# A change to a kernel

A Trainium2 kernel in raw Bass. Each change is traced through the code before it is run; then its result is given, and at the end why.

## The inputs

The reference program's inputs, by name, type and shape:

~~~text
L0_attn_hidden_states: float32 [1, 1024, 512]
L0_attn_in_proj_w: float32 [18560, 512]
L0_attn_conv_w: float32 [10240, 1, 4]
L0_attn_conv_b: float32 [10240]
L0_attn_dt_bias: float32 [128]
L0_attn_A_log: float32 [128]
L0_attn_D: float32 [128]
L0_attn_norm_weight: float32 [8192]
L0_attn_out_proj_w: float32 [512, 8192]
L0_ffn_W_base: float32 [512, 512]
L0_ffn_b_base: float32 [512]
L0_ffn_W_router: float32 [8, 512]
L0_ffn_A_stack: float32 [8, 16, 512]
L0_ffn_B_stack: float32 [8, 512, 16]
~~~

## The kernel

This version passes the check below. Parts that the changes do not touch are left out, as marked.

~~~python
from contextlib import ExitStack
import concourse.bass as bass
from concourse import mybir
ALU = mybir.AluOpType
ACT = mybir.ActivationFunctionType
AX = mybir.AxisListType.X
F32 = mybir.dt.float32
F32R = mybir.dt.float32r
BF16 = mybir.dt.bfloat16
P = 128
T = 1024
D = 512
KD = D // P
H = 128
HP = 64
G = 8
CH = 128
NC = T // CH
HALF = 512
CPH = HALF // CH
NT = H // 2
NE, RANK = 8, 16
SCALING = 32.0 / RANK
EPS = 1e-5
STEP_FLOOR = -120.0
GRID_MAGIC = 1.5 * 2.0 ** 14
MASKED = -30000.0
NPART = 3
ROWS = NPART * (1 + CPH)
def program(nc, x, w_tiles, w_bc, w_dt, prm, prm_bc, dt_bias, a_log, norm_w, w2, w_base, w_ra, w_lora_b, b_base, out):
    pos_parts = nc.dram_tensor("pos_parts", (H, 2 * NPART, T), BF16, kind="Internal").ap()
    neg_parts = nc.dram_tensor("neg_parts", (H, 2, 2 * NPART, HALF), BF16, kind="Internal").ap()
    decay_chunk = nc.dram_tensor("decay_chunk", (H, NC), F32, kind="Internal").ap()
    gated = nc.dram_tensor("gated", (NT, P, T), F32, kind="Internal").ap()
    ffn_gate = nc.dram_tensor("ffn_gate", (NC, P, D), F32, kind="Internal").ap()
    with ExitStack() as ctx:
        bank = [ctx.enter_context(nc.psum_tensor(f"bank{i}", [P, 512], F32)) for i in range(8)]
        def keep(name, shape, dt):
            return ctx.enter_context(nc.sbuf_tensor(name, shape, dt))
# ... lines 40 to 43 left out
        ident = keep("ident", [P, P], F32)
# ... lines 45 to 50 left out
def setup_block(nc, bank, xt_hi, xt_lo, dt_tok, decay_tok, ident, x, w_dt, dt_bias, a_log, w_base, w_ra,
                w_lora_b, b_base, pos_parts, neg_parts, decay_chunk, ffn_gate):
    RA = NE + NE * RANK
    with ExitStack() as ctx:
        def sb(name, shape, dt):
            return ctx.enter_context(nc.sbuf_tensor(name, shape, dt))
        def sem(name):
            return ctx.enter_context(nc.semaphore(name))
# ... lines 59 to 90 left out
        base = sb("base", [P, NC, D], F32)
# ... lines 92 to 95 left out
        first = sb("first", [P, NC, NE], F32)
# ... lines 97 to 130 left out
        V_Z = 2 * NC + 1 + 1 + 2
        V_W = V_Z + 1
        V_TAIL = V_W + 6 + 5 + 2 + 10 + 3 + 3
        V_LOGIT = V_TAIL + 2
        with nc.Block() as block:
# ... lines 136 to 158 left out
            def _(pool):
                pool.memset(ident[:], 0.0).then_inc(ident_made, 1)
                pool.wait_ge(ident_made, 1)
                pool.affine_select(out=ident[:], in_=ident[:], compare_op=ALU.not_equal, fill=1.0, base=0,
                                   pattern=[[-1, P]], channel_multiplier=1).then_inc(ident_made, 1)
                for buf, n in ((reset, CH), (reset8, NE)):
                    pool.memset(buf[:], 1.0).then_inc(resets_made, 1)
                pool.wait_ge(resets_made, 2)
                for buf in (reset, reset8):
                    pool.memset(buf[:, :, 0:1], 0.0).then_inc(resets_made, 1)
                for n, (s, hi, lo) in enumerate(((wdt_s, wdt_hi, wdt_lo), (wra_s, wra_hi, wra_lo), (wb_s, wb_hi, wb_lo))):
                    pool.wait_ge(wsplit_hi, n + 1)
                    pool.tensor_tensor(lo[:], s[:], hi[:].bitcast(F32), ALU.subtract).then_inc(wsplit_lo, 1)
# ... lines 172 to 316 left out
            def _(pe):
# ... lines 318 to 365 left out
                for t in range(NC):
                    if t >= 4:
                        pe.wait_ge(lora_added, t - 3)
                    pe.matmul(bank[t % 4][:], hmix_t[:, t * P:(t + 1) * P], lora_b[:], start=True, stop=True).then_inc(lora_psum, 1)
def for_each_tile(eng, start_group, tile):
    def group(j, last):
        start_group(j, last)
        with eng.Fori(0, G // 2 - 1) as g2:
            for par in range(2):
                tile(j, g2 * 2 + par, par, j * 8 + g2 * 2 + par, True, True, False)
        for par in range(2):
            g = G - 2 + par
            tile(j, g, par, j * 8 + g, not (last and par), not last, bool(par) and not last)
    with eng.Fori(0, G - 1) as j:
        group(j, False)
    group(G - 1, True)
def scan_block(nc, bank, xt_hi, xt_lo, dt_tok, decay_tok, ident, sumsq, w_tiles, w_bc, prm, prm_bc,
               pos_parts, neg_parts, decay_chunk, gated):
    with ExitStack() as ctx:
        def sb(name, shape, dt):
            return ctx.enter_context(nc.sbuf_tensor(name, shape, dt))
        def sem(name):
            return ctx.enter_context(nc.semaphore(name))
        proj, turn, expo, yoff, ydiag = bank[0:2], bank[2:4], bank[4:6], bank[6], bank[7]
# ... lines 390 to 392 left out
        g_t = sb("g_t", [P, T], F32)
        b_t = sb("b_t", [P, T], F32)
        w_s = sb("w_s", [P, KD, 2, P], F32)
        w_hi = [sb(f"w_hi{i}", [P, KD, 2, P], F32R) for i in range(2)]
        w_lo = [sb(f"w_lo{i}", [P, KD, 2, P], F32R) for i in range(2)]
        wbc_s = sb("wbc_s", [P, KD, 2, P], F32)
        wbc_hi = sb("wbc_hi", [P, KD, 2, P], F32R)
        wbc_lo = sb("wbc_lo", [P, KD, 2, P], F32R)
        prm_s = [sb(f"prm_s{i}", [P, 8], F32) for i in range(2)]
        prmbc_s = sb("prmbc_s", [P, 2, 8], F32)
        PAD = 3
        pre = [sb(f"pre{i}", [P, PAD + T], F32) for i in range(2)]
        conv = sb("conv", [P, T], F32)
        hs_t = [sb(f"hs_t{i}", [P, T], F32) for i in range(2)]
        sgate = [sb(f"sgate{i}", [P, T], F32) for i in range(2)]
        x_dt = sb("x_dt", [P, NC, 2, HP], F32)
        x_dec = sb("x_dec", [P, NC, 2, HP], F32)
        decay = [[sb(f"decay{h}{u}", [P, HALF], F32) for u in range(2)] for h in range(2)]
        state = sb("state", [P, NC, P], F32)
        from_start = sb("from_start", [P, T], F32)
        y = sb("y", [P, T], F32)
        sq = sb("sq", [P, T], F32)
        exp_r = [sb(f"exp_r{i}", [P, 2, T], BF16) for i in range(2)]
        exp_l = [sb(f"exp_l{i}", [P, 4, P], BF16) for i in range(2)]
        own_r = [sb(f"own_r{i}", [P, T], BF16) for i in range(2)]
        dec_s = [sb(f"dec_s{i}", [P, 2, NC], F32) for i in range(2)]
        sel = sb("sel", [P, 2, HP], BF16)
        ident_b = sb("ident_b", [P, P], BF16)
        causal = sb("causal", [P, CPH, CH], BF16)
        w_in = sem("w_in")
        wbc_in = sem("wbc_in")
        prm_in = sem("prm_in")
        rows_in = sem("rows_in")
        gated_out = sem("gated_out")
        consts = sem("scan_consts")
# ... lines 428 to 434 left out
        conv_step = sem("conv_step")
        silu_done = sem("silu_done")
        gate_done = sem("gate_done")
        bc_turned = sem("bc_turned")
        bc_copied = sem("bc_copied")
        c_moved = sem("c_moved")
        turned = sem("turned")
        x_done = sem("x_done")
        xdec_done = sem("xdec_done")
        expo_done = sem("expo_done")
        exp_done = sem("exp_done")
        mix_done = sem("mix_done")
        state_psum = sem("state_psum")
        state_step = sem("state_step")
        ydiag_done = sem("ydiag_done")
        yoff_done = sem("yoff_done")
        y_step = sem("y_step")
        sq_done = sem("sq_done")
        sumsq_done = sem("sumsq_done")
        HS = slice(0, HALF), slice(HALF, T)
        STATE_STEPS = 1 + 2 * (NC - 2)
        def conv_base(j, g):
            return j * 80 + g * 8 + 24
        def proj_base(j, g):
            return j * 36 + g * 4 + 8
        START = 1
        rings = (y_step, yoff_done, state_psum, sumsq_done, ydiag_done, xdec_done, exp_done, gated_out, state_step)
        with nc.Block() as block:
            @block.sync
            def _(sp):
# ... lines 465 to 475 left out
                sp.dma_start(w_s[:], w_tiles[0]).then_inc(w_in, 16)
                sp.dma_start(prm_s[0][:], prm[0]).then_inc(prm_in, 16)
                sp.dma_start(wbc_s[:], w_bc[0]).then_inc(wbc_in, 16)
                sp.dma_start(prmbc_s[:], prm_bc[0]).then_inc(wbc_in, 16)
                sp.wait_ge(consts, 16)
                load_rows(0, 0)
                sp.wait_ge(w_lo_done, 1)
                sp.dma_start(w_s[:], w_tiles[1]).then_inc(w_in, 16)
                def start_group(j, last):
                    if not last:
                        sp.wait_ge(wbc_lo_done, j + 1)
                        sp.wait_ge(conv_step, j * 80 + 24)
                        sp.dma_start(wbc_s[:], w_bc[j + 1]).then_inc(wbc_in, 16)
                        sp.dma_start(prmbc_s[:], prm_bc[j + 1]).then_inc(wbc_in, 16)
                def tile(j, g, par, q, has_next, has_second, makes_group):
                    if has_second:
                        sp.wait_ge(w_lo_done, q + 2)
                        sp.dma_start(w_s[:], w_tiles[q + 2]).then_inc(w_in, 16)
                    if has_next:
                        sp.wait_ge(y_step, START + q * 8)
                        sp.wait_ge(rows_in, q * 96 + 96)
                        sp.dma_start(prm_s[1 - par][:], prm[q + 1]).then_inc(prm_in, 16)
                        load_rows(q + 1, 1 - par)
                    sp.wait_ge(y_step, START + q * 8 + 8)
                    sp.dma_start(gated[q], y[:]).then_inc(gated_out, 16)
                for_each_tile(sp, start_group, tile)
                sp.wait_ge(gated_out, START + NT * 16)
            @block.gpsimd
            def _(pool):
                for ring in rings:
                    pool.sem_inc(ring, START)
                for i in range(2):
                    pool.memset(exp_r[i][:], 0.0).then_inc(consts, 1)
                    pool.memset(exp_l[i][:], 1.0).then_inc(consts, 1)
                    pool.memset(own_r[i][:], 0.0).then_inc(consts, 1)
                pool.memset(sel[:], 1.0).then_inc(consts, 1)
                pool.memset(causal[:], 0.0).then_inc(consts, 1)
                pool.wait_ge(consts, 8)
                for i in range(2):
                    v4 = exp_r[i][:].rearrange("r h (u c t) -> r (h u) c t", u=2, c=CPH)
                    n = 0
                    for part in range(2):
                        for a in range(NPART):
# ... lines 519 to 523 left out
                            n += 1
                            ins.then_inc(exp_const if n < 6 else consts, 1)
                pool.affine_select(out=sel[:, 0, :], in_=sel[:, 0, :], compare_op=ALU.is_ge, fill=0.0,
                                   base=2 * NPART - 1, pattern=[[0, HP]], channel_multiplier=-1).then_inc(consts, 1)
                pool.affine_select(out=sel[:, 1, :], in_=sel[:, 1, :], compare_op=ALU.is_ge, fill=0.0,
                                   base=-2 * NPART, pattern=[[0, HP]], channel_multiplier=1).then_inc(consts, 1)
                pool.affine_select(out=causal[:], in_=causal[:], compare_op=ALU.is_ge, fill=MASKED, base=0,
                                   pattern=[[0, CPH], [1, CH]], channel_multiplier=-1).then_inc(consts, 1)
                pool.tensor_copy(ident_b[:], ident[:]).then_inc(consts, 1)
                pool.memset(pre[0][:, 0:PAD], 0.0).then_inc(consts, 1)
                pool.memset(pre[1][:, 0:PAD], 0.0).then_inc(consts, 1)
                pool.memset(y[:], 0.0).then_inc(consts, 1)
                pool.memset(sumsq[:], 0.0).then_inc(consts, 1)
                def split_low(n, buf):
                    pool.wait_ge(w_hi_done, n)
                    pool.tensor_tensor(w_lo[buf][:], w_s[:], w_hi[buf][:].bitcast(F32), ALU.subtract).then_inc(w_lo_done, 1)
                def split_low_bc(n):
                    pool.wait_ge(wbc_hi_done, n)
                    pool.tensor_tensor(wbc_lo[:], wbc_s[:], wbc_hi[:].bitcast(F32), ALU.subtract).then_inc(wbc_lo_done, 1)
                def add_squares(n, slot):
                    for u in range(2):
                        pool.wait_ge(sq_done, n + u + 1)
                        dst = sumsq[:, slot, HS[u]]
                        pool.tensor_tensor(dst, dst, sq[:, HS[u]], ALU.add).then_inc(sumsq_done, 1)
                split_low(1, 0)
                split_low_bc(1)
                split_low(2, 1)
                pool.wait_ge(consts, 18)
                def start_group(j, last):
                    pass
                def tile(j, g, par, q, has_next, has_second, makes_group):
                    for u in range(2):
                        pool.wait_ge(x_done, q * 2 + u + 1)
                        pool.wait_ge(state_psum, START + q * 2)
                        pool.tensor_tensor(x_dec[:, CPH * u:CPH * (u + 1)], x_dt[:, CPH * u:CPH * (u + 1)],
                                           decay_tok[:, CPH * u:CPH * (u + 1), bass.ds(q * 2, 2)].unsqueeze(3)
                                           .to_broadcast([P, CPH, 2, HP]), ALU.mult).then_inc(xdec_done, 1)
                    if makes_group:
                        split_low_bc(j + 2)
                    if has_second:
                        pool.wait_ge(proj_done, proj_base(j, g))
                        split_low(q + 3, par)
                    pool.wait_ge(sumsq_done, START + q * 2)
                    add_squares(q * 2, g)
                for_each_tile(pool, start_group, tile)
                pool.wait_ge(sumsq_done, START + NT * 2)
                add_squares(NT * 2, 0)
            @block.scalar
            def _(act):
                def split_high(n, buf):
                    act.wait_ge(w_in, n * 16)
                    act.activation(w_hi[buf][:], w_s[:], ACT.Copy).then_inc(w_hi_done, 1)
                def split_high_bc(n):
                    act.wait_ge(wbc_in, n * 32)
                    act.activation(wbc_hi[:], wbc_s[:], ACT.Copy).then_inc(wbc_hi_done, 1)
                def evacuate(n, u, dst):
                    act.wait_ge(proj_done, n + 1)
                    act.activation(dst[:, PAD + u * HALF:PAD + (u + 1) * HALF], proj[u][:], ACT.Copy).then_inc(proj_free, 1)
                def silu_conv(n, u, dst):
                    act.wait_ge(conv_step, n + 7 + u)
                    act.activation(dst[:, HS[u]], conv[:, HS[u]], ACT.Silu).then_inc(silu_done, 1)
                def silu_gate(n, u, dst):
                    act.wait_ge(proj_done, n + 1)
                    act.activation(dst[:, HS[u]], proj[u][:], ACT.Silu).then_inc(proj_free, 1)
                def squares(q2):
                    for u in range(2):
                        act.wait_ge(sumsq_done, START + q2)
                        act.activation(sq[:, HS[u]], y[:, HS[u]], ACT.Square).then_inc(sq_done, 1)
                def make_bc(j):
                    act.wait_ge(conv_step, j * 80 + 8)
                    for i in range(2):
                        for u in range(2):
                            evacuate(j * 36 + 4 + 2 * i + u, u, pre[i])
                    act.wait_ge(bc_copied, j * 4)
                    act.wait_ge(c_moved, j)
                    for i, dst in enumerate((b_t, c_next)):
                        for u in range(2):
                            silu_conv(j * 80 + 8 + 8 * i, u, dst)
                split_high(1, 0)
                split_high_bc(1)
                act.wait_ge(consts, 18)
                for u in range(2):
                    evacuate(u, u, pre[0])
                for u in range(2):
                    silu_gate(2 + u, u, sgate[0])
                for u in range(2):
                    silu_conv(0, u, hs_t[0])
                split_high(2, 1)
                make_bc(0)
                def start_group(j, last):
                    act.wait_ge(silu_done, j * 20 + 6)
                    act.wait_ge(yoff_done, START + j * 16)
                    act.activation(c_t[:], c_next[:], ACT.Copy).then_inc(c_moved, 1)
                def tile(j, g, par, q, has_next, has_second, makes_group):
                    act.wait_ge(ydiag_done, START + q * 2)
                    for u in range(2):
                        for h in range(2):
                            act.wait_ge(expo_done, q * 6 + 2 * u + h + 1)
                            act.activation(decay[h][u][:], expo[h][:], ACT.Exp).then_inc(exp_done, 1)
                        if has_next:
                            if u == 0:
                                act.wait_ge(conv_step, conv_base(j, g))
                            evacuate(proj_base(j, g) + u, u, pre[0])
                    act.wait_ge(y_step, START + q * 8)
                    for u in range(2):
                        act.wait_ge(expo_done, q * 6 + 5 + u)
                        act.activation(from_start[:, HS[u]], expo[u][:], ACT.Exp).then_inc(exp_done, 1)
                    if makes_group:
                        split_high_bc(j + 2)
                    if has_next:
                        silu_gate(proj_base(j, g) + 2, 0, sgate[1 - par])
                    squares(q * 2)
                    if has_second:
                        act.wait_ge(proj_done, proj_base(j, g))
                        split_high(q + 3, par)
                    if has_next:
                        for u in range(2):
                            silu_conv(conv_base(j, g), u, hs_t[1 - par])
                        silu_gate(proj_base(j, g) + 3, 1, sgate[1 - par])
                    if makes_group:
                        make_bc(j + 1)
                for_each_tile(act, start_group, tile)
                act.wait_ge(y_step, START + NT * 8)
                squares(NT * 2)
            @block.vector
            def _(dve):
                def convolve(n, src, taps, ready, earlier_silu):
                    for s in range(4):
                        for u in range(2):
                            out = conv[:, HS[u]]
                            tap = 3 - s
                            inp = src[:, u * HALF + tap:u * HALF + tap + HALF]
                            if s == 0:
                                dve.wait_ge(proj_free, ready + u)
                                if earlier_silu is not None:
                                    dve.wait_ge(silu_done, earlier_silu + u)
                                ins = dve.tensor_scalar(out, inp, taps[:, 3:4], taps[:, 4:5], ALU.mult, ALU.add)
                            else:
                                dve.wait_ge(conv_step, n + 2 * (s - 1) + u + 1)
                                ins = dve.scalar_tensor_tensor(out=out, in0=inp, scalar=taps[:, tap:tap + 1], in1=out,
                                                               op0=ALU.mult, op1=ALU.add)
                            ins.then_inc(conv_step, 1)
                def scale_by_dt(q, u):
                    dve.wait_ge(turned, q * 2 + u + 1)
                    dve.tensor_tensor(x_dt[:, CPH * u:CPH * (u + 1)],
                                      turn[u][:].rearrange("s (c h p) -> s c h p", c=CPH, h=2),
                                      dt_tok[:, CPH * u:CPH * (u + 1), bass.ds(q * 2, 2)].unsqueeze(3)
                                      .to_broadcast([P, CPH, 2, HP]), ALU.mult).then_inc(x_done, 1)
# ... lines 672 to 685 left out
                def finish(q, par, u):
                    cols = HS[u]
                    b = q * 8 + 4 * u
                    first = CH if u == 0 else 0
                    at = slice(u * HALF + first, (u + 1) * HALF)
                    if u == 0:
                        dve.wait_ge(sq_done, q * 2 + 2)
                        dve.wait_ge(gated_out, START + q * 16)
                    dve.wait_ge(ydiag_done, START + q * 2 + u + 1)
                    dve.scalar_tensor_tensor(out=y[:, cols], in0=hs_t[par][:, cols], scalar=prm_s[par][:, 5:6],
                                             in1=ydiag[:], op0=ALU.mult, op1=ALU.add).then_inc(y_step, 1)
                    dve.wait_ge(yoff_done, START + q * 2 + u + 1)
                    dve.wait_ge(exp_done, START + q * 6 + 5 + u)
                    dve.tensor_tensor(from_start[:, at], from_start[:, at], yoff[:, first:], ALU.mult).then_inc(y_step, 1)
                    dve.wait_ge(y_step, START + b + 2)
                    dve.tensor_tensor(y[:, at], y[:, at], from_start[:, at], ALU.add).then_inc(y_step, 1)
                    dve.wait_ge(y_step, START + b + 3)
                    dve.tensor_tensor(y[:, cols], y[:, cols], sgate[par][:, cols], ALU.mult).then_inc(y_step, 1)
                dve.wait_ge(consts, 18)
                dve.wait_ge(prm_in, 16)
                def convolve_bc(j):
                    dve.wait_ge(wbc_in, j * 32 + 32)
                    for i in range(2):
                        convolve(j * 80 + 8 + 8 * i, pre[i], prmbc_s[:, i, :], j * 36 + 5 + 2 * i, j * 20 + 1 + 2 * i)
                convolve(0, pre[0], prm_s[0], 1, None)
                convolve_bc(0)
                def start_group(j, last):
                    for u in range(2):
                        dve.wait_ge(bc_turned, j * 4 + u + 1)
                        dve.tensor_copy(b_tok[:, CPH * u:CPH * (u + 1), :].rearrange("t c n -> t (c n)"),
                                        turn[u][:]).then_inc(bc_copied, 1)
                    for u in range(2):
                        dve.wait_ge(bc_turned, j * 4 + u + 3)
                        dve.tensor_copy(g_t[:, HS[u]], turn[u][:]).then_inc(bc_copied, 1)
                def tile(j, g, par, q, has_next, has_second, makes_group):
                    dve.wait_ge(bc_copied, j * 4 + 4)
                    dve.wait_ge(xdec_done, START + q * 2)
                    for u in range(2):
                        scale_by_dt(q, u)
                    for u in range(2):
                        for h in range(2):
                            dve.wait_ge(exp_done, START + q * 6 + 2 * u + h + 1)
                            dve.tensor_tensor(decay[h][u][:], decay[h][u][:], g_t[:, HS[u]],
                                              ALU.mult).then_inc(mix_done, 1)
                    if has_next:
                        dve.wait_ge(prm_in, q * 16 + 32)
                        convolve(conv_base(j, g), pre[0], prm_s[1 - par], proj_base(j, g) + 1, j * 20 + g * 2 + 5)
                    dve.wait_ge(rows_in, q * 96 + 96)
                    chain_states(q, par, 0, NC - 1)
                    for u in range(2):
                        finish(q, par, u)
                    if makes_group:
                        convolve_bc(j + 1)
                for_each_tile(dve, start_group, tile)
            @block.tensor
            def _(pe):
                def project(n, side, u, hi, lo):
                    if not (isinstance(n, int) and n < 2):
                        pe.wait_ge(proj_free, n - 1)
                    terms = [(w, xx, k) for w, xx in ((hi, xt_hi), (lo, xt_hi), (hi, xt_lo)) for k in range(KD)]
                    for i, (w, xx, k) in enumerate(terms):
                        mm = pe.matmul(proj[u][:], w[:, k, side, :], xx[:, k, HS[u]], start=(i == 0), stop=(i == len(terms) - 1))
                    mm.then_inc(proj_done, 1)
                def turn_tile(src, u):
                    for i in range(CPH):
                        c = CPH * u + i
                        mm = pe.transpose(turn[u][:, i * P:(i + 1) * P], src[:, c * CH:(c + 1) * CH], ident[:])
                    return mm
                def exponents(q, par, h, u):
                    pe.matmul(expo[h][:], ident_b[:], causal[:].rearrange("s c l -> s (c l)"), start=True, stop=False)
                    pe.matmul(expo[h][:], exp_l[par][:, 2 * h + u, :], exp_r[par][:, h, HS[u]], start=False,
                              stop=True).then_inc(expo_done, 1)
                def new_states(q, u):
                    pe.wait_ge(xdec_done, START + q * 2 + u + 1)
                    for i in range(min(CPH, NC - 1 - CPH * u)):
                        c = CPH * u + i
                        mm = pe.matmul(turn[u][:, i * P:(i + 1) * P], b_tok[:, c, :],
                                       x_dec[:, c].rearrange("t h p -> t (h p)"), start=True, stop=True)
                    mm.then_inc(state_psum, 1)
                def in_chunk(q, u):
                    pe.wait_ge(y_step, START + q * 8 + u)
                    for h in range(2):
                        pe.wait_ge(mix_done, q * 4 + 2 * u + h + 1)
                        for i in range(CPH):
                            c = CPH * u + i
                            mm = pe.matmul(ydiag[h * HP:(h + 1) * HP, i * CH:(i + 1) * CH], x_dt[:, c, h, :],
                                           decay[h][u][:, i * CH:(i + 1) * CH], start=True, stop=True)
                    mm.then_inc(ydiag_done, 1)
                def off_chunk(q, u):
                    if u:
                        pe.wait_ge(y_step, START + q * 8 + 2)
                    for i in range(CPH):
                        c = CPH * u + i
                        if c == 0:
                            continue
                        pe.wait_ge(state_step, START + q * STATE_STEPS + (1 if c == 1 else 2 * c - 1))
                        mm = pe.matmul(yoff[:, i * CH:(i + 1) * CH], state[:, c, :], c_t[:, c * CH:(c + 1) * CH],
                                       start=True, stop=True)
                    mm.then_inc(yoff_done, 1)
                def project_bc(j):
                    pe.wait_ge(wbc_lo_done, j + 1)
                    for n, (side, u) in enumerate(((0, 0), (0, 1), (1, 0), (1, 1))):
                        project(j * 36 + 4 + n, side, u, wbc_hi, wbc_lo)
                pe.wait_ge(w_lo_done, 1)
                for n, (side, u) in enumerate(((0, 0), (0, 1), (1, 0), (1, 1))):
                    project(n, side, u, w_hi[0], w_lo[0])
                project_bc(0)
                pe.wait_ge(consts, 18)
                def start_group(j, last):
                    pe.wait_ge(state_step, START + j * 8 * STATE_STEPS)
                    for u in range(2):
                        pe.wait_ge(silu_done, j * 20 + 3 + u)
                        turn_tile(b_t, u).then_inc(bc_turned, 1)
                    for u in range(2):
                        pe.wait_ge(silu_done, j * 20 + 5 + u)
                        pe.wait_ge(bc_copied, j * 4 + u + 1)
                        for i in range(CPH):
                            c = CPH * u + i
                            cols = slice(c * CH, (c + 1) * CH)
                            mm = pe.matmul(turn[u][:, i * P:(i + 1) * P], b_t[:, cols], c_next[:, cols], start=True, stop=True)
                        mm.then_inc(bc_turned, 1)
                def tile(j, g, par, q, has_next, has_second, makes_group):
                    def project_next(side, u):
                        if has_next:
                            project(proj_base(j, g) + 2 * side + u, side, u, w_hi[1 - par], w_lo[1 - par])
                    for h in range(2):
                        pe.wait_ge(rows_in, q * 96 + 96)
                        pe.wait_ge(exp_done, START + q * 6)
                        exponents(q, par, h, 0)
                    pe.wait_ge(bc_copied, j * 4 + 4)
                    pe.wait_ge(state_step, START + q * STATE_STEPS)
                    for u in range(2):
                        pe.wait_ge(silu_done, j * 20 + g * 2 + 5 + u)
                        turn_tile(hs_t[par], u).then_inc(turned, 1)
                    if has_next:
                        pe.wait_ge(w_lo_done, q + 2)
                    project_next(0, 0)
                    for h in range(2):
                        pe.wait_ge(exp_done, START + q * 6 + 1 + h)
                        exponents(q, par, h, 1)
                    project_next(0, 1)
                    for u in range(2):
                        pe.wait_ge(exp_done, START + q * 6 + 3 + u)
                        pe.matmul(expo[u][:], sel[:].rearrange("r h p -> r (h p)"), own_r[par][:, HS[u]],
                                  start=True, stop=True).then_inc(expo_done, 1)
                    pe.wait_ge(x_done, q * 2 + 2)
                    new_states(q, 0)
                    project_next(1, 0)
                    new_states(q, 1)
                    in_chunk(q, 0)
                    pe.wait_ge(c_moved, j + 1)
                    off_chunk(q, 0)
                    project_next(1, 1)
                    in_chunk(q, 1)
                    off_chunk(q, 1)
                    if makes_group:
                        project_bc(j + 1)
                for_each_tile(pe, start_group, tile)
def output_block(nc, bank, sumsq, norm_w, w2, gated, ffn_gate, x, out):
    with ExitStack() as ctx:
        def sb(name, shape, dt):
            return ctx.enter_context(nc.sbuf_tensor(name, shape, dt))
        def sem(name):
            return ctx.enter_context(nc.semaphore(name))
# ... lines 850 to 901 left out
            def _(pool):
                pool.memset(ones[:], 1.0).then_inc(c0, 1)
                pool.memset(zero_b[:], 0.0).then_inc(c0, 1)
                pool.memset(eps_col[:], EPS).then_inc(c0, 1)
                with pool.Fori(0, NT // 2) as q2:
                    for par in range(2):
                        q = q2 * 2 + par
                        pool.wait_ge(w2hi_done, q + 1)
                        pool.tensor_tensor(w2_lo[par][:], w2_s[par][:], w2_hi[par][:].bitcast(F32),
                                           ALU.subtract).then_inc(w2lo_done, 1)
            @block.scalar
            def _(act):
                act.wait_ge(c0, 3)
                for n in range(2 * G):
                    act.wait_ge(ssq_done, n + 1)
                    act.activation(rms[:, n // 2, (n % 2) * HALF:(n % 2 + 1) * HALF], bank[n % 8][:], ACT.Sqrt,
                                   bias=eps_col[:], scale=1.0 / T).then_inc(root_done, 1)
                def high_parts(q, q2, par):
                    act.wait_ge(w2_in[par], q2 * 16 + 16)
                    act.activation(w2_hi[par][:], w2_s[par][:], ACT.Copy).then_inc(w2hi_done, 1)
                    act.wait_ge(normed, q + 1)
                    act.activation(yn_hi[par][:], yq[par][:], ACT.Copy).then_inc(yhi_done, 1)
                for q in range(2):
                    high_parts(q, 0, q)
                with act.Fori(1, NT // 2) as q2:
                    for par in range(2):
                        q = q2 * 2 + par
                        act.wait_ge(tile_done, q - 1)
                        high_parts(q, q2, par)
# ... lines 931 to 980 left out
def kernel(**inputs):
# ... lines 982 to 989 left out
    def stationary(rows):
        return rows.reshape(-1, P, KD, P).transpose(0, 3, 2, 1)
    def packs(first, second):
        return np.stack([stationary(first), stationary(second)], axis=3)
# ... lines 994 to 1028 left out
    aps = [nc.dram_tensor(f"in_{k}", v.shape, mybir.dt.from_np(v.dtype), kind="ExternalInput").ap() for k, v in arrays.items()]
    out = nc.dram_tensor("out_0", (NC, P, D), F32, kind="ExternalOutput").ap()
# ... lines 1031 to 1034 left out
~~~

## The check

Each version is built for the chip and then run in the instruction-level simulator with its race detector on. The run must end, and the outputs must be finite and agree with the reference within bounds. A version can fail by a data race, a semaphore race, a deadlock, NaN or inf, wrong values, a read of memory that it has not written, or a refusal by the build. The simulator fills memory that was never written with NaN and refuses most reads of bytes that still belong to an earlier tile. The race detector takes semaphore waits and drains, with what follows from them, as order. Queue order serves between TensorE's matmuls and transposes, except in the row-tile case below; on another engine it does not order a compute instruction's write after an earlier compute instruction's read, whatever the distance. It also counts as data races, when nothing orders them, two engines on one PSUM bank and 32-partition quadrant, reads included; two matmuls from different row tiles of one tiling mode into one bank and quadrant; and two Pool instructions in which different Q7 cores both read or both write the same 16 partitions, the cores being counted from each operand's start partition. A wait on an engine's compute instruction covers its earlier compute instructions. Most reads of SBUF or PSUM bytes last written under another tensor's name are refused, padding included.

## Change 1, to the kernel above

~~~diff
--- before.py
+++ after.py
@@ -24,7 +24,6 @@
 EPS = 1e-5
 STEP_FLOOR = -120.0
 GRID_MAGIC = 1.5 * 2.0 ** 14
-MASKED = -30000.0
 NPART = 3
 ROWS = NPART * (1 + CPH)
 def program(nc, x, w_tiles, w_bc, w_dt, prm, prm_bc, dt_bias, a_log, norm_w, w2, w_base, w_ra, w_lora_b, b_base, out):
@@ -372,10 +371,10 @@
         start_group(j, last)
         with eng.Fori(0, G // 2 - 1) as g2:
             for par in range(2):
-                tile(j, g2 * 2 + par, par, j * 8 + g2 * 2 + par, True, True, False)
+                tile(j, g2 * 2 + par, par, j * 8 + g2 * 2 + par, True, True, False, False)
         for par in range(2):
             g = G - 2 + par
-            tile(j, g, par, j * 8 + g, not (last and par), not last, bool(par) and not last)
+            tile(j, g, par, j * 8 + g, not (last and par), not last, not par and not last, bool(par) and not last)
     with eng.Fori(0, G - 1) as j:
         group(j, False)
     group(G - 1, True)
@@ -417,8 +416,7 @@
         own_r = [sb(f"own_r{i}", [P, T], BF16) for i in range(2)]
         dec_s = [sb(f"dec_s{i}", [P, 2, NC], F32) for i in range(2)]
         sel = sb("sel", [P, 2, HP], BF16)
-        ident_b = sb("ident_b", [P, P], BF16)
-        causal = sb("causal", [P, CPH, CH], BF16)
+        causal = sb("causal", [P, CPH, CH], F32)
         w_in = sem("w_in")
         wbc_in = sem("wbc_in")
         prm_in = sem("prm_in")
@@ -442,6 +440,7 @@
         x_done = sem("x_done")
         xdec_done = sem("xdec_done")
         expo_done = sem("expo_done")
+        expo_free = sem("expo_free")
         exp_done = sem("exp_done")
         mix_done = sem("mix_done")
         state_psum = sem("state_psum")
@@ -452,13 +451,16 @@
         sq_done = sem("sq_done")
         sumsq_done = sem("sumsq_done")
         HS = slice(0, HALF), slice(HALF, T)
+        LAST = G - 1
         STATE_STEPS = 1 + 2 * (NC - 2)
+        def proj_base(j, g):
+            return j * 36 + g * 4 + (12 if isinstance(g, int) and g == LAST else 8)
         def conv_base(j, g):
-            return j * 80 + g * 8 + 24
-        def proj_base(j, g):
-            return j * 36 + g * 4 + 8
+            return j * 80 + g * 8 + (40 if isinstance(g, int) and g == LAST else 24)
+        def silu_base(j, g):
+            return j * 20 + g * 2 + (10 if isinstance(g, int) and g == LAST else 6)
         START = 1
-        rings = (y_step, yoff_done, state_psum, sumsq_done, ydiag_done, xdec_done, exp_done, gated_out, state_step)
+        rings = (y_step, yoff_done, state_psum, sumsq_done, ydiag_done, xdec_done, exp_done, expo_free, gated_out, state_step)
         with nc.Block() as block:
             @block.sync
             def _(sp):
@@ -477,17 +479,17 @@
                 sp.dma_start(prm_s[0][:], prm[0]).then_inc(prm_in, 16)
                 sp.dma_start(wbc_s[:], w_bc[0]).then_inc(wbc_in, 16)
                 sp.dma_start(prmbc_s[:], prm_bc[0]).then_inc(wbc_in, 16)
-                sp.wait_ge(consts, 16)
+                sp.wait_ge(consts, 15)
                 load_rows(0, 0)
                 sp.wait_ge(w_lo_done, 1)
                 sp.dma_start(w_s[:], w_tiles[1]).then_inc(w_in, 16)
                 def start_group(j, last):
                     if not last:
                         sp.wait_ge(wbc_lo_done, j + 1)
-                        sp.wait_ge(conv_step, j * 80 + 24)
+                        sp.wait_ge(conv_step, j * 80 + 16)
                         sp.dma_start(wbc_s[:], w_bc[j + 1]).then_inc(wbc_in, 16)
                         sp.dma_start(prmbc_s[:], prm_bc[j + 1]).then_inc(wbc_in, 16)
-                def tile(j, g, par, q, has_next, has_second, makes_group):
+                def tile(j, g, par, q, has_next, has_second, starts_group, ends_group):
                     if has_second:
                         sp.wait_ge(w_lo_done, q + 2)
                         sp.dma_start(w_s[:], w_tiles[q + 2]).then_inc(w_in, 16)
@@ -509,7 +511,7 @@
                     pool.memset(exp_l[i][:], 1.0).then_inc(consts, 1)
                     pool.memset(own_r[i][:], 0.0).then_inc(consts, 1)
                 pool.memset(sel[:], 1.0).then_inc(consts, 1)
-                pool.memset(causal[:], 0.0).then_inc(consts, 1)
+                pool.memset(causal[:], 1.0).then_inc(consts, 1)
                 pool.wait_ge(consts, 8)
                 for i in range(2):
                     v4 = exp_r[i][:].rearrange("r h (u c t) -> r (h u) c t", u=2, c=CPH)
@@ -527,9 +529,8 @@
                                    base=2 * NPART - 1, pattern=[[0, HP]], channel_multiplier=-1).then_inc(consts, 1)
                 pool.affine_select(out=sel[:, 1, :], in_=sel[:, 1, :], compare_op=ALU.is_ge, fill=0.0,
                                    base=-2 * NPART, pattern=[[0, HP]], channel_multiplier=1).then_inc(consts, 1)
-                pool.affine_select(out=causal[:], in_=causal[:], compare_op=ALU.is_ge, fill=MASKED, base=0,
+                pool.affine_select(out=causal[:], in_=causal[:], compare_op=ALU.is_ge, fill=0.0, base=0,
                                    pattern=[[0, CPH], [1, CH]], channel_multiplier=-1).then_inc(consts, 1)
-                pool.tensor_copy(ident_b[:], ident[:]).then_inc(consts, 1)
                 pool.memset(pre[0][:, 0:PAD], 0.0).then_inc(consts, 1)
                 pool.memset(pre[1][:, 0:PAD], 0.0).then_inc(consts, 1)
                 pool.memset(y[:], 0.0).then_inc(consts, 1)
@@ -545,20 +546,20 @@
                         pool.wait_ge(sq_done, n + u + 1)
                         dst = sumsq[:, slot, HS[u]]
                         pool.tensor_tensor(dst, dst, sq[:, HS[u]], ALU.add).then_inc(sumsq_done, 1)
+                split_low_bc(1)
                 split_low(1, 0)
-                split_low_bc(1)
                 split_low(2, 1)
-                pool.wait_ge(consts, 18)
+                pool.wait_ge(consts, 17)
                 def start_group(j, last):
                     pass
-                def tile(j, g, par, q, has_next, has_second, makes_group):
+                def tile(j, g, par, q, has_next, has_second, starts_group, ends_group):
                     for u in range(2):
                         pool.wait_ge(x_done, q * 2 + u + 1)
                         pool.wait_ge(state_psum, START + q * 2)
                         pool.tensor_tensor(x_dec[:, CPH * u:CPH * (u + 1)], x_dt[:, CPH * u:CPH * (u + 1)],
                                            decay_tok[:, CPH * u:CPH * (u + 1), bass.ds(q * 2, 2)].unsqueeze(3)
                                            .to_broadcast([P, CPH, 2, HP]), ALU.mult).then_inc(xdec_done, 1)
-                    if makes_group:
+                    if starts_group:
                         split_low_bc(j + 2)
                     if has_second:
                         pool.wait_ge(proj_done, proj_base(j, g))
@@ -589,46 +590,49 @@
                     for u in range(2):
                         act.wait_ge(sumsq_done, START + q2)
                         act.activation(sq[:, HS[u]], y[:, HS[u]], ACT.Square).then_inc(sq_done, 1)
-                def make_bc(j):
-                    act.wait_ge(conv_step, j * 80 + 8)
+                def evacuate_bc(j):
                     for i in range(2):
                         for u in range(2):
-                            evacuate(j * 36 + 4 + 2 * i + u, u, pre[i])
-                    act.wait_ge(bc_copied, j * 4)
-                    act.wait_ge(c_moved, j)
+                            evacuate(j * 36 + 2 * i + u, u, pre[i])
+                def silu_bc(j):
                     for i, dst in enumerate((b_t, c_next)):
                         for u in range(2):
-                            silu_conv(j * 80 + 8 + 8 * i, u, dst)
+                            silu_conv(j * 80 + 8 * i, u, dst)
+                split_high_bc(1)
                 split_high(1, 0)
-                split_high_bc(1)
-                act.wait_ge(consts, 18)
+                act.wait_ge(consts, 17)
+                evacuate_bc(0)
+                act.wait_ge(conv_step, 8)
                 for u in range(2):
-                    evacuate(u, u, pre[0])
+                    evacuate(4 + u, u, pre[0])
+                silu_bc(0)
                 for u in range(2):
-                    silu_gate(2 + u, u, sgate[0])
+                    silu_gate(6 + u, u, sgate[0])
+                split_high(2, 1)
                 for u in range(2):
-                    silu_conv(0, u, hs_t[0])
-                split_high(2, 1)
-                make_bc(0)
+                    silu_conv(16, u, hs_t[0])
                 def start_group(j, last):
-                    act.wait_ge(silu_done, j * 20 + 6)
+                    act.wait_ge(silu_done, j * 20 + 4)
                     act.wait_ge(yoff_done, START + j * 16)
                     act.activation(c_t[:], c_next[:], ACT.Copy).then_inc(c_moved, 1)
-                def tile(j, g, par, q, has_next, has_second, makes_group):
+                def tile(j, g, par, q, has_next, has_second, starts_group, ends_group):
                     act.wait_ge(ydiag_done, START + q * 2)
                     for u in range(2):
                         for h in range(2):
                             act.wait_ge(expo_done, q * 6 + 2 * u + h + 1)
-                            act.activation(decay[h][u][:], expo[h][:], ACT.Exp).then_inc(exp_done, 1)
+                            act.activation(decay[h][u][:], expo[h][:], ACT.Relu, scale=-1.0).then_inc(expo_free, 1)
+                        for h in range(2):
+                            act.wait_ge(expo_free, START + q * 6 + 2 * u + h + 1)
+                            act.activation(decay[h][u][:], decay[h][u][:], ACT.Exp, scale=-1.0).then_inc(exp_done, 1)
                         if has_next:
                             if u == 0:
-                                act.wait_ge(conv_step, conv_base(j, g))
+                                act.wait_ge(conv_step, conv_base(j, g) - (8 if ends_group else 0))
                             evacuate(proj_base(j, g) + u, u, pre[0])
                     act.wait_ge(y_step, START + q * 8)
                     for u in range(2):
                         act.wait_ge(expo_done, q * 6 + 5 + u)
-                        act.activation(from_start[:, HS[u]], expo[u][:], ACT.Exp).then_inc(exp_done, 1)
-                    if makes_group:
+                        act.activation(from_start[:, HS[u]], expo[u][:], ACT.Exp).then_inc(expo_free, 1)
+                    if starts_group:
                         split_high_bc(j + 2)
                     if has_next:
                         silu_gate(proj_base(j, g) + 2, 0, sgate[1 - par])
@@ -636,12 +640,14 @@
                     if has_second:
                         act.wait_ge(proj_done, proj_base(j, g))
                         split_high(q + 3, par)
+                    if ends_group:
+                        silu_bc(j + 1)
                     if has_next:
                         for u in range(2):
                             silu_conv(conv_base(j, g), u, hs_t[1 - par])
                         silu_gate(proj_base(j, g) + 3, 1, sgate[1 - par])
-                    if makes_group:
-                        make_bc(j + 1)
+                    if starts_group:
+                        evacuate_bc(j + 1)
                 for_each_tile(act, start_group, tile)
                 act.wait_ge(y_step, START + NT * 8)
                 squares(NT * 2)
@@ -695,47 +701,52 @@
                     dve.scalar_tensor_tensor(out=y[:, cols], in0=hs_t[par][:, cols], scalar=prm_s[par][:, 5:6],
                                              in1=ydiag[:], op0=ALU.mult, op1=ALU.add).then_inc(y_step, 1)
                     dve.wait_ge(yoff_done, START + q * 2 + u + 1)
-                    dve.wait_ge(exp_done, START + q * 6 + 5 + u)
+                    dve.wait_ge(expo_free, START + q * 6 + 5 + u)
                     dve.tensor_tensor(from_start[:, at], from_start[:, at], yoff[:, first:], ALU.mult).then_inc(y_step, 1)
                     dve.wait_ge(y_step, START + b + 2)
                     dve.tensor_tensor(y[:, at], y[:, at], from_start[:, at], ALU.add).then_inc(y_step, 1)
                     dve.wait_ge(y_step, START + b + 3)
                     dve.tensor_tensor(y[:, cols], y[:, cols], sgate[par][:, cols], ALU.mult).then_inc(y_step, 1)
-                dve.wait_ge(consts, 18)
+                dve.wait_ge(consts, 17)
                 dve.wait_ge(prm_in, 16)
-                def convolve_bc(j):
+                def convolve_bc(j, i):
                     dve.wait_ge(wbc_in, j * 32 + 32)
-                    for i in range(2):
-                        convolve(j * 80 + 8 + 8 * i, pre[i], prmbc_s[:, i, :], j * 36 + 5 + 2 * i, j * 20 + 1 + 2 * i)
-                convolve(0, pre[0], prm_s[0], 1, None)
-                convolve_bc(0)
+                    first = isinstance(j, int) and j == 0 and i == 0
+                    convolve(j * 80 + 8 * i, pre[i], prmbc_s[:, i, :], j * 36 + 1 + 2 * i,
+                             None if first else j * 20 - 1 + 2 * i)
+                convolve_bc(0, 0)
+                convolve_bc(0, 1)
+                convolve(16, pre[0], prm_s[0], 5, 3)
                 def start_group(j, last):
                     for u in range(2):
                         dve.wait_ge(bc_turned, j * 4 + u + 1)
                         dve.tensor_copy(b_tok[:, CPH * u:CPH * (u + 1), :].rearrange("t c n -> t (c n)"),
-                                        turn[u][:]).then_inc(bc_copied, 1)
+                                        expo[u][:]).then_inc(bc_copied, 1)
                     for u in range(2):
                         dve.wait_ge(bc_turned, j * 4 + u + 3)
-                        dve.tensor_copy(g_t[:, HS[u]], turn[u][:]).then_inc(bc_copied, 1)
-                def tile(j, g, par, q, has_next, has_second, makes_group):
+                        dve.tensor_tensor(g_t[:, HS[u]], turn[u][:], causal[:].rearrange("s c l -> s (c l)"),
+                                          ALU.mult).then_inc(bc_copied, 1)
+                def tile(j, g, par, q, has_next, has_second, starts_group, ends_group):
                     dve.wait_ge(bc_copied, j * 4 + 4)
                     dve.wait_ge(xdec_done, START + q * 2)
                     for u in range(2):
                         scale_by_dt(q, u)
                     for u in range(2):
                         for h in range(2):
-                            dve.wait_ge(exp_done, START + q * 6 + 2 * u + h + 1)
+                            dve.wait_ge(exp_done, START + q * 4 + 2 * u + h + 1)
                             dve.tensor_tensor(decay[h][u][:], decay[h][u][:], g_t[:, HS[u]],
                                               ALU.mult).then_inc(mix_done, 1)
+                    if ends_group:
+                        convolve_bc(j + 1, 1)
                     if has_next:
                         dve.wait_ge(prm_in, q * 16 + 32)
-                        convolve(conv_base(j, g), pre[0], prm_s[1 - par], proj_base(j, g) + 1, j * 20 + g * 2 + 5)
+                        convolve(conv_base(j, g), pre[0], prm_s[1 - par], proj_base(j, g) + 1, silu_base(j, g) - 1)
                     dve.wait_ge(rows_in, q * 96 + 96)
                     chain_states(q, par, 0, NC - 1)
                     for u in range(2):
                         finish(q, par, u)
-                    if makes_group:
-                        convolve_bc(j + 1)
+                    if starts_group:
+                        convolve_bc(j + 1, 0)
                 for_each_tile(dve, start_group, tile)
             @block.tensor
             def _(pe):
@@ -746,14 +757,13 @@
                     for i, (w, xx, k) in enumerate(terms):
                         mm = pe.matmul(proj[u][:], w[:, k, side, :], xx[:, k, HS[u]], start=(i == 0), stop=(i == len(terms) - 1))
                     mm.then_inc(proj_done, 1)
-                def turn_tile(src, u):
+                def turn_tile(src, u, banks):
                     for i in range(CPH):
                         c = CPH * u + i
-                        mm = pe.transpose(turn[u][:, i * P:(i + 1) * P], src[:, c * CH:(c + 1) * CH], ident[:])
+                        mm = pe.transpose(banks[u][:, i * P:(i + 1) * P], src[:, c * CH:(c + 1) * CH], ident[:])
                     return mm
                 def exponents(q, par, h, u):
-                    pe.matmul(expo[h][:], ident_b[:], causal[:].rearrange("s c l -> s (c l)"), start=True, stop=False)
-                    pe.matmul(expo[h][:], exp_l[par][:, 2 * h + u, :], exp_r[par][:, h, HS[u]], start=False,
+                    pe.matmul(expo[h][:], exp_l[par][:, 2 * h + u, :], exp_r[par][:, h, HS[u]], start=True,
                               stop=True).then_inc(expo_done, 1)
                 def new_states(q, u):
                     pe.wait_ge(xdec_done, START + q * 2 + u + 1)
@@ -785,47 +795,48 @@
                 def project_bc(j):
                     pe.wait_ge(wbc_lo_done, j + 1)
                     for n, (side, u) in enumerate(((0, 0), (0, 1), (1, 0), (1, 1))):
-                        project(j * 36 + 4 + n, side, u, wbc_hi, wbc_lo)
+                        project(j * 36 + n, side, u, wbc_hi, wbc_lo)
+                project_bc(0)
                 pe.wait_ge(w_lo_done, 1)
                 for n, (side, u) in enumerate(((0, 0), (0, 1), (1, 0), (1, 1))):
-                    project(n, side, u, w_hi[0], w_lo[0])
-                project_bc(0)
-                pe.wait_ge(consts, 18)
+                    project(4 + n, side, u, w_hi[0], w_lo[0])
+                pe.wait_ge(consts, 17)
                 def start_group(j, last):
+                    pe.wait_ge(expo_free, START + j * 48)
                     pe.wait_ge(state_step, START + j * 8 * STATE_STEPS)
                     for u in range(2):
+                        pe.wait_ge(silu_done, j * 20 + 1 + u)
+                        turn_tile(b_t, u, expo).then_inc(bc_turned, 1)
+                    for u in range(2):
                         pe.wait_ge(silu_done, j * 20 + 3 + u)
-                        turn_tile(b_t, u).then_inc(bc_turned, 1)
-                    for u in range(2):
-                        pe.wait_ge(silu_done, j * 20 + 5 + u)
-                        pe.wait_ge(bc_copied, j * 4 + u + 1)
                         for i in range(CPH):
                             c = CPH * u + i
                             cols = slice(c * CH, (c + 1) * CH)
                             mm = pe.matmul(turn[u][:, i * P:(i + 1) * P], b_t[:, cols], c_next[:, cols], start=True, stop=True)
                         mm.then_inc(bc_turned, 1)
-                def tile(j, g, par, q, has_next, has_second, makes_group):
+                def tile(j, g, par, q, has_next, has_second, starts_group, ends_group):
                     def project_next(side, u):
                         if has_next:
                             project(proj_base(j, g) + 2 * side + u, side, u, w_hi[1 - par], w_lo[1 - par])
                     for h in range(2):
                         pe.wait_ge(rows_in, q * 96 + 96)
-                        pe.wait_ge(exp_done, START + q * 6)
+                        pe.wait_ge(bc_copied, j * 4 + 2)
+                        pe.wait_ge(expo_free, START + q * 6)
                         exponents(q, par, h, 0)
                     pe.wait_ge(bc_copied, j * 4 + 4)
                     pe.wait_ge(state_step, START + q * STATE_STEPS)
                     for u in range(2):
                         pe.wait_ge(silu_done, j * 20 + g * 2 + 5 + u)
-                        turn_tile(hs_t[par], u).then_inc(turned, 1)
+                        turn_tile(hs_t[par], u, turn).then_inc(turned, 1)
                     if has_next:
                         pe.wait_ge(w_lo_done, q + 2)
                     project_next(0, 0)
                     for h in range(2):
-                        pe.wait_ge(exp_done, START + q * 6 + 1 + h)
+                        pe.wait_ge(expo_free, START + q * 6 + 1 + h)
                         exponents(q, par, h, 1)
                     project_next(0, 1)
                     for u in range(2):
-                        pe.wait_ge(exp_done, START + q * 6 + 3 + u)
+                        pe.wait_ge(expo_free, START + q * 6 + 3 + u)
                         pe.matmul(expo[u][:], sel[:].rearrange("r h p -> r (h p)"), own_r[par][:, HS[u]],
                                   start=True, stop=True).then_inc(expo_done, 1)
                     pe.wait_ge(x_done, q * 2 + 2)
@@ -834,11 +845,11 @@
                     new_states(q, 1)
                     in_chunk(q, 0)
                     pe.wait_ge(c_moved, j + 1)
+                    project_next(1, 1)
                     off_chunk(q, 0)
-                    project_next(1, 1)
                     in_chunk(q, 1)
                     off_chunk(q, 1)
-                    if makes_group:
+                    if starts_group:
                         project_bc(j + 1)
                 for_each_tile(pe, start_group, tile)
 def output_block(nc, bank, sumsq, norm_w, w2, gated, ffn_gate, x, out):
~~~

### Trace

1. Hunks in order.
- `MASKED` goes.
- `tile` gains an eighth argument: `makes_group` becomes `starts_group` (g=6) and `ends_group` (g=7).
- `ident_b` goes; `causal` becomes F32 (1024 to 2048 bytes a partition).
- New semaphore `expo_free`, added to `rings`. `proj_base` and `conv_base` are renumbered; `silu_base` is new.
- SP: `consts` 16 to 15, `conv_step` wait j*80+16.
- Pool: `causal` is a 1/0 mask, the bc split comes first, `consts` 17.
- ACT: `make_bc` is split into `evacuate_bc` (g=6) and `silu_bc` (g=7); decay is Relu then Exp.
- DVE: `b_tok` is copied from `expo`, `g_t` is `turn` times `causal`, and the two bc convolutions fall in different tiles.
- PE: the mask matmul is gone, transposes of `b_t` go to `expo`, bc is projected first, and `project_next(1, 1)` moves before `off_chunk(q, 0)`.

2. Does the `consts` total fit? 6+1+1 = 8 memsets, 2 from the `exp_r` loops (10), two selects on `sel` (12), `causal` 13, `pre` 14 and 15, `y` 16, `sumsq` 17. All five users of 17 match. SP's 15 still means through `pre[1]`, as 16 did with `ident_b`.

3. Projection numbers. For j=0: bc 0..3, tile 0 at 4..7, g=0 gives 8, g=6 gives 32..35. `project_bc(1)` at the end of g=6 is 36..39, and g=7 gives 28+12 = 40..43, so group 1's tile 0 is 36+4. Inside the loop `g` is an expression at most 5, so the `isinstance` branch matters only for the static g=7. ACT evacuates in the same order: 32, 33, 34, 35, then `evacuate_bc(j + 1)` 36..39, then 40. `project` n waits `proj_free` n-1, which is the evacuation of n-2, the same bank. At startup ACT does 0..3, 4, 5, 6, 7. The counts agree.

4. Convolution and silu numbers. bc 0..15, tile 0 16..23, g=6 72..79, bc(1,0) 80..87, bc(1,1) 88..95, g=7 56+40 = 96. DVE issues them in that order. Silus: bc 0..3, tile 0 4 and 5, g=6 18 and 19, bc 20..23, g=7 24 and 25. Reuse of `conv`: bc(1,0) waits `silu_done` 19+u (18 and 19 done); bc(1,1) waits 21+u; g=7 waits `silu_base`-1 = 23+u. At startup: None, 1+u, 3+u. PE reads `hs_t` at `j * 20 + g * 2 + 5 + u`, silu 4 for g=0. Every read follows its own silu.

5. Can `evacuate_bc` overwrite `pre[0]` while DVE reads it? In g=6 it follows `silu_conv(conv_base(j, g), u, ...)`, which waited `conv_step` 79 and 80, so tile 7's convolution is finished. Then g=7's evacuation 40 waits `conv_base(j, g) - 8` = 88, the end of bc(1,0). `pre[1]` was last read by bc(j,1), already below those values. Its readiness waits are 37+u and 39+u, evacuations 36..39. Ordered.

6. Removed waits `bc_copied` j*4 and `c_moved` j in `make_bc`. `silu_bc(j + 1)` writes `b_t` and `c_next` in g=7 of group j. Readers are PE in `start_group(j)` and ACT's own copy into `c_t`. ACT has since waited on `expo_done`, issued by PE after those matmuls. ACT queue order does not order its own copy before this write, but PE waits `c_moved` j+1 in each tile ahead of `in_chunk(q, 1)`, and ACT waits the resulting `ydiag_done`. That closes both.

7. A cycle in g=7? DVE's bc(1,1) waits `silu_done` 21 from ACT, which first needs `from_start`, `silu_gate(42)`, `squares` and `split_high`. `silu_gate` needs PE's 42, after `new_states(q, 0)`, needing `x_done` and `xdec_done`; DVE's scaling precedes the convolution, and Pool needs that and the previous tile's `state_psum`. `squares(q * 2)` needs tile q-1's sums and the previous `y_step`. The split's `proj_done` 40 comes from the end of tile 6. SP's `w_tiles[q + 2]` waits Pool's earlier split. Nothing there needs DVE beyond the mix. ACT then runs silu 20..23 against convolutions 80..95 without another blocker.

8. A cycle in g=6? PE's `project` 36 waits `proj_free` 35 and 37 waits 36, from `silu_gate` 34 and 35; ACT gets there after convolution 79, done by DVE before `chain_states`. DVE's `finish` uses only PE work before `project_bc`. DVE's bc(1,0) waits 37, ACT's first bc evacuation. Pool's `split_low_bc(j + 2)` waits ACT's split, placed after `from_start`, and Pool's `x_dec` is already issued. The loads come from SP's `start_group(j)`, where `conv_step` j*80+16 and `wbc_lo_done` j+1 already hold. `project_bc(j + 1)` waits `wbc_lo_done` j+2. No cycle.

9. The startup order: DVE bc(0,1) needs silu 0, ACT needs evacuations 4 and 5, PE needs `w_lo_done` 1, and Pool gets `w_hi` from `split_high(1, 0)`, issued before the `consts` wait. SP's second `w_s` load needs only that split and `consts` 15. It drains.

10. `expo` banks. `expo_free` gains 4 Relu plus 2 `from_start`, 6 a tile. PE waits START+6q, then +1+h, then +3+u: each is the reader of the bank about to be written. `start_group` waits START+j*48, all eight tiles, before transposing `b_t` there. The first exponents wait `bc_copied` j*4+2, both `b_tok` copies. PSUM_COLLISION, which the Trainium skill's PSUM page gives for two engines on one bank and quadrant, is thus kept off. `turn` receives the `g_t` products after `state_step` for the whole group, and `hs_t` transposes wait `bc_copied` j*4+4. The dropped `bc_copied` wait protected a bank no longer shared.

11. The decay pair. Relu writes `decay[h][u]` after `ydiag_done` START+2q; Exp waits `expo_free` START+6q+2u+h+1, its own Relu; DVE waits `exp_done` START+4q+2u+h+1, with 4 a tile. `finish` waits `expo_free` START+6q+5+u for `from_start`. The ring's Pool increment precedes the `consts` that ACT and PE wait on.

12. Values. exp(-relu(-x)) is exp(min(x, 0)); positive exponents where l-s < 0 become 1, finite, then `g_t` is zero there: `affine_select` keeps l-s >= 0, and `g_t` is [s, l] from `b_t` as stationary and `c_next` as moving. The lone exponent matmul now has `start=True`, so no stale accumulation.

13. Operands: the `g_t` multiply takes one PSUM and one SBUF input, both 512 wide, F32, from partition 0, which the Vector rules allow. `g_t`'s own earlier mix reads are ordered through `mix_done`, PE and `bc_turned`. SBUF grows by 768 bytes, and the total cannot be formed.

14. PE's moved projection: `project_next(1, 1)` waits `proj_free` base+2, the u=1 evacuation, independent of `off_chunk`. `c_moved` still precedes `off_chunk`. `chain_states` and `load_rows` are left out in part; a hidden use of `exp_done` there cannot be judged.

15. Forecast: no fault followed to an end. The riskiest new access is `silu_bc` overwriting `b_t` and `c_next` inside the old group, closed by `pe.wait_ge(c_moved, j + 1)` followed by ACT's `ydiag_done` wait. A pass is expected.

Verdict before the run: it passes the check (chance of passing: 88 in 100).

### Result

The version passed the check.

## Why change 1 passed

A near version deadlocked:

~~~text
DeadlockException: Deadlock detected!
simulate(): machine quiescent with 9 timeline(s) still parked — deadlock:
  Core 0: DVE waits for ACT, ACT waits for DVE.
  The program has branches, so an instruction said to be still to come may never run.
  Core 0: DVE is stuck at I-3081 (TensorTensor, kernel.py:737): exp_done (Sem160) is 31 and must be >= 32. ACT I-1654 (Activation, kernel.py:626) adds 1 on each pass of its loop, and ACT is stuck in that loop at I-1977; 31 more instructions would add to it.
[cut]
~~~

From that version to this one:

~~~diff
--- before.py
+++ after.py
@@ -627,5 +627,5 @@
                         if has_next:
                             if u == 0:
-                                act.wait_ge(conv_step, conv_base(j, g))
+                                act.wait_ge(conv_step, conv_base(j, g) - (8 if ends_group else 0))
                             evacuate(proj_base(j, g) + u, u, pre[0])
                     act.wait_ge(y_step, START + q * 8)
~~~

The easiest place to break is ACT's evacuation inside the decay loop of a group's last tile. There DVE runs `convolve_bc(j + 1, 1)` after the four mixes and before the next tile's convolution, so `conv_base(0, 7)` is 56+40 = 96, while `conv_step` stands at 88 until the mixes are over. ACT evacuates between the u=0 and u=1 exponentials. `conv_base(j, g) - (8 if ends_group else 0)` therefore asks for 88, the end of `convolve_bc(j + 1, 0)`. DVE runs that in tile 6, and it is the last earlier reader of `pre[0]`, so the lower count still protects the buffer.

The near version asked for 96. Its message has DVE parked with `exp_done` at 31, needing 32. For q=7 the u=1, h=0 mix waits 1+28+2+0+1 = 32, and `exp_done` stood at 1+28+2 = 31. ACT's u=1 exponential sits behind its `conv_step` wait, and convolutions 88..95 sit behind that mix: a cycle. The printed part of the message names no wait of ACT's, but the single differing line identifies it. The deciding rule is that ACT and DVE each run their stream in order, so a wait must not need work that the other engine issues after waiting on something this one issues later.

On a chip. No chip run of this version is shown, and a pass in the simulator leaves that open.

The trace in hindsight. The outcome was right. Step 5 decided it: it derives 88 and shows that `pre[0]` is safe. Step 7 looks for a cycle in g=7 but starts at `from_start`; it never sets ACT's evacuation wait against DVE's u=1 mix, and step 15 names a different riskiest place.

Step 2 is false: "All five users of 17 match". Four waits use 17: Pool, ACT, DVE and PE; SP uses 15. Step 8's "already hold" is false for j=0, where nothing orders SP's arrival after `conv_step` 16; it is an ordinary wait, met by startup work.

Step 14 left open a hidden `exp_done` use in `chain_states`, and `load_rows`; the pass settles both for the simulator.

To carry over. When work on one engine is inserted between two convolutions, recheck every wait whose count now includes it: confirm that the inserted work does not itself follow a wait on something the waiting engine issues later, and that the lowered count still covers the last reader of the overwritten buffer.
